# A change to a kernel

A Trainium2 kernel in raw Bass. Each change is traced through the code before it is run; then its result is given, and at the end why.

## The inputs

From the reference program:

~~~python
kernel_name = 'mk_perceiver_d1_seqx_r4_7905e2'
~~~

The reference program's inputs, by name, type and shape:

~~~text
x: float32 [2, 256, 256]
ctx_1024: float32 [2, 4096, 256]
L0_xattn_Wq: float32 [256, 256]
L0_xattn_bq: float32 [256]
L0_xattn_Wk: float32 [256, 256]
L0_xattn_bk: float32 [256]
L0_xattn_Wv: float32 [256, 256]
L0_xattn_bv: float32 [256]
L0_xattn_Wo: float32 [256, 256]
L0_xattn_bo: float32 [256]
L0_attn_W_kv: float32 [256, 64]
L0_attn_g_kv: float32 [64]
L0_attn_W_kdec: float32 [64, 256]
L0_attn_W_vdec: float32 [64, 256]
L0_attn_W_q: float32 [256, 128]
L0_attn_W_qdec: float32 [128, 256]
L0_attn_W_krope: float32 [256, 512]
L0_attn_W_qrope: float32 [128, 512]
L0_attn_W_o: float32 [256, 256]
L0_ffn_router_W: float32 [256, 8]
L0_ffn_router_b: float32 [8]
L0_ffn_W1: float32 [8, 256, 1024]
L0_ffn_b1: float32 [8, 1024]
L0_ffn_W2: float32 [8, 1024, 256]
L0_ffn_b2: float32 [8, 256]
~~~

## The kernel

This version passes the check below. Parts that the changes do not touch are left out, as marked.

~~~python
from contextlib import ExitStack
import numpy as np
import concourse.bass as bass
from concourse import mybir
F32 = mybir.dt.float32
BF16 = mybir.dt.bfloat16
ALU = mybir.AluOpType
ACT = mybir.ActivationFunctionType
AXX = mybir.AxisListType.X
P = 128
B, NQ, C = 2, 256, 256
NKV = 4096
H, D = 16, 16
TOK = B * NQ
TT = TOK // P
KT = C // P
CHUNK = 512
NCHUNK = B * NKV // CHUNK
CT = CHUNK // P
HG = 4
GROUPS = H // HG
NG = B * GROUPS
UNITS = NKV // P
QUARTERS = 4
MAXC = NKV // CHUNK
STACK = 6 * D
LN_EPS = 1e-5
E = 8
F = 1024
FT = F // P
TILES = TOK // P + E - 1
def wait_past(eng, sem, value):
    if not (isinstance(value, int) and value <= 0):
        eng.wait_ge(sem, value)
class Steps:
    def __init__(self, eng, sem):
        self.eng, self.sem, self.n, self.shift = eng, sem, 0, 0
    def mark(self, ins):
        self.n += 1
        ins.then_inc(self.sem, 1)
        return self.n + self.shift
    def link(self, ins):
        self.eng.wait_ge(self.sem, self.mark(ins))
def cross_attention(nc, top, t):
    with ExitStack() as ctx:
        def sb(name, shape, dt=F32):
            return ctx.enter_context(nc.sbuf_tensor(name, shape, dt))
        def ps(name, shape):
            return ctx.enter_context(nc.psum_tensor(name, shape, F32))
        def sem(name):
            return ctx.enter_context(nc.semaphore(name))
        x1, ident, identb = t["x1"], t["ident"], t["identb"]
        k_parts = nc.dram_tensor("k_parts", [NG, 3 * D, HG, NKV], BF16).ap()
        q_stack = nc.dram_tensor("q_stack", [NG, STACK, HG, NQ], BF16).ap()
        Q_ROWS = (0, 0, 0, 1, 1, 2)
        v_rows = nc.dram_tensor("v_rows", [NG, P, UNITS, HG, D + 1], F32).ap()
# ... lines 57 to 109 left out
        s_tc = sem("ctx_transposed_copied")
# ... lines 111 to 131 left out
        LOADS = 9
        HEAD_PAIR = 5
        head_banks = [score_b[:, 0:2, :].rearrange("p a n -> p (a n)"), score_b[:, 2:4, :].rearrange("p a n -> p (a n)")]
        def head_range(n):
            chunks, jobs = NCHUNK - 2 * HEAD_PAIR, HG * 2 * MAXC
            a = n - 2 * HEAD_PAIR
            return jobs * a // chunks, jobs * (a + 1) // chunks
        def free_job(p, base):
            return base + (p - 2 if p >= 3 else {0: -1, 1: 0, 2: -2}[p])
        HEAD_JOBS = HG * 2 * MAXC + 2
        BODY_JOBS = HEAD_JOBS + 1
        FIRST_T, LAST_T = 2, 27
        def max_jobs_at(tile):
            n, span = HG * 2 * MAXC, LAST_T - FIRST_T + 1
            a = n * max(0, min(span, tile - FIRST_T)) // span
            b = n * max(0, min(span, tile - FIRST_T + 1)) // span
            return range(a, b)
        block = ctx.enter_context(nc.Block())
        @block.gpsimd
        def _(eng):
            eng.memset(ident[:, :], 0.0).then_inc(s_pf, len(probs))
            eng.memset(identb[:, :], 0.0).then_inc(s_id, 1)
            eng.wait_ge(s_pf, len(probs))
            eng.wait_ge(s_id, 1)
            for m in (ident, identb):
                eng.affine_select(out=m[:, :], in_=m[:, :], compare_op=ALU.not_equal, fill=1.0,
                                  base=0, pattern=[[-1, P]], channel_multiplier=1).then_inc(s_id, 1)
            eng.wait_ge(s_id, 3)
            for n, v in enumerate(v_out):
                eng.memset(v[:], 1.0).then_inc(s_ones, 1)
                eng.wait_ge(s_ones, n + 1)
            for n, k in enumerate(kst):
                eng.memset(k[STACK:STACK + 2, :, :], 1.0).then_inc(s_ones, 1)
                eng.wait_ge(s_ones, n + 3)
        @block.sync
        def _(sp):
# ... lines 168 to 179 left out
            R = HG * D
# ... lines 181 to 187 left out
            HALF = NKV // CHUNK
# ... lines 189 to 199 left out
            def project(it, b, more):
                for s in range(2):
                    cn = it * 2 + s
                    n = cn + b * HALF
                    if more:
                        sp.wait_ge(s_tp, n + 1)
                        sp.dma_start(ctx_in[s][:], ctx_rows[:, bass.ds(n + 2, 1), :, :].rearrange("p o j c -> p (o j) c")).then_inc(s_ctx[s], 16)
                    store(s, n, b, cn)
            def load_queries(s, i):
                sp.dma_start(qst[s][0:STACK, :, :].rearrange("p j n -> p (j n)"),
                             q_stack[bass.ds(i, 1), :, :, :].rearrange("o p j n -> p (o j n)")).then_inc(s_q[s], 16)
            def load_keys(s, i, q):
                n = NKV // QUARTERS
                row = 0
                for part_rows in (3 * D, 2 * D, D):
                    src = k_parts[bass.ds(i, 1), 0:part_rows, :, q * n:(q + 1) * n].rearrange("o p j n -> p (o j) n")
                    sp.dma_start(kst[s][row:row + part_rows, :, q * n:(q + 1) * n], src).then_inc(s_kq[s][q], 16)
                    row += part_rows
            def load_values(s, i):
                src = v_rows[bass.ds(i, 1), :, :, :, :].rearrange("o p u h e -> p (o u h e)")
                sp.dma_start(vg[s][:].rearrange("p u h e -> p (u h e)"), src).then_inc(s_vg[s], 16)
            with sp.Fori(0, HALF // 2) as it:
                project(it, 0, True)
            sp.wait_ge(s_qst, 16 * 2 * B * len(Q_ROWS))
            for s in range(2):
                sp.wait_ge(s_ks[s], 2 * 16 * (NCHUNK // 4))
# ... lines 226 to 241 left out
            def next_group(s, i):
                for q in range(QUARTERS):
                    if q == QUARTERS - 1:
                        sp.wait_ge(s_sc, (i - 1) * UNITS)
                        load_queries(s, i)
                    sp.wait_ge(s_pf, (i - 2) * UNITS + (len(probs) + (UNITS // QUARTERS) * (q + 1)))
                    load_keys(s, i, q)
                load_values(s, i)
            with sp.Fori(1, NG // 2) as it:
                for s in range(2):
                    next_group(s, it * 2 + s)
            sp.wait_ge(t["s_aw"], 16 * len(t["attn_src"]))
        @block.scalar
        def _(act):
            act.wait_ge(s_var, 1)
            act.activation(sd[:, :, 1], sd[:, :, 0], ACT.Sqrt).then_inc(s_sd, 1)
            def copy_transposed(n, s):
                act.wait_ge(s_tp, n + 1)
                act.activation(ctxT[s][:, 0, :], banks[0][:, :], ACT.Copy).then_inc(s_tc, 1)
            def project(it, more):
                for s in range(2):
                    n = it * 2 + s
                    if more or s == 0:
                        copy_transposed(n + 1, 1 - s)
                    wait_past(act, s_kr, n)
                    for k in range(KT):
                        act.wait_ge(s_kp, n * KT + (k + 1))
                        act.activation(kf[:, k, :], banks[2 + k][:, :], ACT.Identity, bias=bk[:, k:k + 1]).then_inc(s_kf, 1)
                    act.wait_ge(s_kf, n * KT + KT)
                    wait_past(act, s_ks[s], it * 32)
                    act.activation(parts[s][:, :, 0, :], kf[:, :, :], ACT.Copy).then_inc(s_kh, 1)
                    act.wait_ge(s_vp, n + 1)
                    wait_past(act, s_vs[s], it * 16)
                    for g in range(GROUPS):
                        ins = act.activation(v_out[s][:, g, :, :, 0:D],
                                             score_a[:, :, g * HG * D:(g + 1) * HG * D].rearrange("p t (j d) -> p t j d", d=D),
                                             ACT.Copy)
                    ins.then_inc(s_vr, 1)
            act.wait_ge(s_w, LOADS * 16)
            act.wait_ge(s_ones, 4)
            copy_transposed(0, 0)
            project(0, True)
            with act.Fori(1, NCHUNK // 2 - 1) as it:
                project(it, True)
            project(NCHUNK // 2 - 1, False)
            def copy_output(i):
                act.wait_ge(s_pf, (i + 1) * UNITS + len(probs))
                act.activation(acc_s[:], acc, ACT.Copy).then_inc(s_af, 1)
            def probabilities(i, first):
                for u in range(UNITS):
                    n = i * UNITS + u
                    r = u % len(probs)
                    act.wait_ge(s_sc, n + 1)
                    act.wait_ge(s_pf, n + 1)
                    act.activation(probs[r][:].rearrange("p h n -> p (h n)"),
                                   scores[u % 2], ACT.Exp).then_inc(s_ex, 1)
                    if u == 0 and not first:
                        copy_output(i - 1)
            probabilities(0, True)
            with act.Fori(0, (NG - 2) // 2) as it:
                probabilities(it * 2 + 1, False)
                probabilities(it * 2 + 2, False)
            probabilities(NG - 1, False)
            copy_output(NG - 1)
        @block.vector
        def _(dve):
# ... lines 308 to 316 left out
            dve.wait_ge(s_v, last)
            v.tensor_scalar(sd[:, :, 0], mv[:, :, 1], LN_EPS, None, ALU.add).then_inc(s_var, 1)
            for i in range(TT):
                v.tensor_tensor(x1[:, i, :], x[:, i, :], bo[:, :], ALU.add)
            dve.wait_ge(s_sd, 1)
            st.link(v.reciprocal(sd[:, :, 0], sd[:, :, 1]))
            for i in range(TT):
                v.tensor_scalar(xn[:, i, :], x[:, i, :], mv[:, i, 0:1], sd[:, i, 0:1],
                                ALU.subtract, ALU.mult).then_inc(s_xn, 1)
            dve.wait_ge(s_xt, 1)
            for k in range(KT):
                v.tensor_copy(xT[:, k, :], banks[k][:, :]).then_inc(s_xts, 1)
            def split(src, dst, mid_sem, high):
                if high:
                    st.link(v.tensor_copy(dst[:, :, 0, :], src))
                st.link(v.tensor_tensor(rest[:], src, dst[:, :, 0, :], ALU.subtract))
                st.link(v.tensor_copy(dst[:, :, 1, :], rest[:]))
                v.tensor_tensor(dst[:, :, 2, :], rest[:], dst[:, :, 1, :], ALU.subtract).then_inc(mid_sem, 1)
            qf = xn[:].rearrange("p a c -> p (a c)").rearrange("p (k n) -> p k n", k=KT)
            dve.wait_ge(s_qp, 1)
            for k in range(KT):
                v.tensor_scalar(qf[:, k, :], banks[2 + k][:, :], bq[:, k:k + 1], D ** -0.5,
                                ALU.add, ALU.mult).then_inc(s_qf, 1)
            dve.wait_ge(s_qf, KT)
            split(qf, q3, s_qs, True)
            def copy_transposed(n, s):
                dve.wait_ge(s_tp, n + 1)
                v.tensor_copy(ctxT[s][:, 1, :], banks[1][:, :]).then_inc(s_tc, 1)
            def max_job(job, slot, k, c):
                dve.wait_ge(s_job, job + 1)
                v.reduce_max(maxes[:, k, c:c + 1], slot[:, :], AXX).then_inc(s_jd, 1)
            def make_shift(job):
                dve.wait_ge(s_jd, job)
                st.link(v.reduce_max(mrow[:], maxes[:], AXX))
                st.link(v.tensor_scalar(shift[:, :, 0], mrow[:], -1.0, None, ALU.mult))
                v.scalar_tensor_tensor(out=shift[:, :, 1], in0=mrow[:], scalar=-1.0, in1=shift[:, :, 0],
                                       op0=ALU.mult, op1=ALU.subtract).then_inc(s_sh, 1)
            def shift_job(job, slot, s, a):
                dve.wait_ge(s_job, job + 1)
                v.tensor_copy(qst[s][STACK:STACK + 2, 2 * a:2 * a + 2, :].rearrange("p h n -> p (h n)"),
                              slot[STACK:STACK + 2, :]).then_inc(s_jd, 1)
            def out_job(job, slot, i):
                dve.wait_ge(s_job, job + 1)
                dve.wait_ge(s_jd, job)
                rows = slot[:, 0:2 * P].rearrange("p (q j r) -> p q j r", q=2, j=HG)
                st.link(v.reciprocal(recip[:], rows[:, :, :, D]))
                v.tensor_tensor(o[:, :, bass.ds(i, 1), :, :].rearrange("p q o j d -> p q (o j) d"),
                                rows[:, :, :, 0:D], recip[:].unsqueeze(3).to_broadcast([P, 2, HG, D]),
                                ALU.mult).then_inc(s_jd, 1)
            PER_PAIR = 4
            def project(it, more, head=None):
# ... lines 368 to 384 left out
            def head_jobs(n, step):
                a, b = head_range(n)
                lots = [a, min(a + 5, b), min(a + 7, b), min(a + 9, b), b]
                for m in range(lots[step], lots[step + 1]):
                    max_job(m, head_banks[m % 2], m % 8, m // 8)
# ... lines 390 to 402 left out
            PER_LOOP = 6
            def group(slot_of, base, i, s, first, last):
                p = 0
                if not first:
# ... lines 407 to 432 left out
            for k in range(KT):
                v.tensor_scalar(oT[:, k, :], banks[k][:, :], bv[:, k:k + 1], None, ALU.add).then_inc(s_otc, 1)
            dve.wait_ge(s_y, 1)
            for i in range(TT):
                v.tensor_tensor(x1[:, i, :], score_a[:, i, :], x1[:, i, :], ALU.add).then_inc(t["s_x1"], 1)
        @block.tensor
        def _(pe):
# ... lines 440 to 452 left out
            def transposes(n, s, uses):
                pe.wait_ge(s_ctx[s], 16 * (uses + 1))
                wait_past(pe, s_tc, n * KT)
                for k in range(KT):
                    for j in range(CT):
                        mm = pe.transpose(banks[k][:, j * P:(j + 1) * P], ctx_in[s][:, j, k * P:(k + 1) * P], ident[:, :])
                mm.then_inc(s_tp, 1)
            def max_job(free, bank, s, m):
                k, c = m % 8, m // 8
                if free is not None:
                    pe.wait_ge(s_jd, free)
                pe.matmul(bank, qst[s][0:STACK, k // 2, (k % 2) * P:(k % 2 + 1) * P],
                          kst[s][0:STACK, k // 2, c * CHUNK:(c + 1) * CHUNK], start=True, stop=True).then_inc(s_job, 1)
            def project(it, more, head=False):
                for s in range(2):
                    n = it * 2 + s
                    todo = list(range(*head_range(n))) if head else []
                    def head_job():
                        if todo:
                            m = todo.pop(0)
                            if m == 0:
                                pe.wait_ge(s_q[0], 16)
                            if m % 16 == 0:
                                pe.wait_ge(s_kq[0][m // 16], 48)
                            max_job(m - 1 if m >= 2 else None, head_banks[m % 2], 0, m)
                    if more or s == 0:
                        transposes(n + 1, 1 - s, it + s)
                    pe.wait_ge(s_tc, n * KT + KT)
                    wait_past(pe, s_kf, n * KT)
                    for h in range(KT):
# ... lines 483 to 504 left out
            def shift_job(free, slot, a):
                pe.wait_ge(s_jd, free)
                for m in range(4):
                    mm = pe.matmul(slot[STACK:STACK + 2, m * P:(m + 1) * P], shift[:, 4 * a + m, :],
                                   identb[:, :], start=True, stop=True)
                mm.then_inc(s_job, 1)
            def out_job(free, slot, copied):
                pe.wait_ge(s_jd, free)
                pe.wait_ge(s_af, copied)
                for q in range(2):
                    mm = pe.transpose(slot[:, q * P:(q + 1) * P], acc_s[:, q * P:(q + 1) * P], ident[:, :])
                mm.then_inc(s_job, 1)
            def unit_scores(s, n, u):
                if n is not None:
                    pe.wait_ge(s_ex, n - 1)
                for j in range(HG):
                    mm = pe.matmul((score_a, score_b)[u % 2][:, j, :], kst[s][:, j, u * P:(u + 1) * P],
                                   qst[s][:, j, :], start=True, stop=True)
                mm.then_inc(s_sc, 1)
            def unit_values(s, n, u):
                pe.wait_ge(s_ex, n + 1)
                for j in range(HG):
                    mm = pe.matmul(acc[32 * j:32 * j + D + 1, :], vg[s][:, u, j, :], probs[u % len(probs)][:, j, :],
                                   start=(u == 0), stop=(u == UNITS - 1))
                mm.then_inc(s_pf, 1)
            def group(slot_of, base, free, i, s, uses, first, last):
                p = 0
                for u in range(UNITS):
# ... lines 533 to 535 left out
                    elif not last:
                        if u + 2 == UNITS:
                            pe.wait_ge(s_jd, base + p)
                        unit_scores(1 - s, n + 2, u + 2 - UNITS)
                    if u == 0:
# ... lines 541 to 568 left out
            for u in range(2):
                unit_scores(0, None, u)
            group(lambda p: side[(p + 2) % 3], HEAD_JOBS, lambda p: HEAD_JOBS + p - 2, 0, 0, 0, True, False)
            with pe.Fori(0, (NG - 2) // 2) as it:
                base = it * (2 * BODY_JOBS) + 2 * HEAD_JOBS
                group(lambda p: side[p % 3], base, lambda p: free_job(p, base), it * 2 + 1, 1, it, False, False)
                group(lambda p: side[(BODY_JOBS + p) % 3], base + BODY_JOBS, lambda p: base + (BODY_JOBS + p - 2),
                      it * 2 + 2, 0, it + 1, False, False)
            base = 2 * HEAD_JOBS + (NG - 2) * BODY_JOBS
            group(lambda p: side[p % 3], base, lambda p: free_job(p, base), NG - 1, 1, (NG - 2) // 2, False, True)
            out_job(base, side[1], NG)
            pe.wait_ge(s_jd, base + 2)
            for k in range(KT):
                for i in range(TT):
                    b, q = i // 2, i % 2
                    rows = o[:, q, b * GROUPS + 2 * k:b * GROUPS + 2 * k + 2, :, :].rearrange("p g j d -> p (g j d)")
                    mm = pe.transpose(banks[k][:, i * P:(i + 1) * P], rows, ident[:, :])
            mm.then_inc(s_ot, 1)
            pe.wait_ge(s_otc, KT)
            for i in range(TT):
                for k in range(KT):
                    mm = pe.matmul(score_a[:, i, :], oT[:, k, i * P:(i + 1) * P], wo[:, k, :],
                                   start=(k == 0), stop=(k == KT - 1))
            mm.then_inc(s_y, 1)
def latent_attention(nc, t):
    T = NQ
    RQ, RK, RD = 128, 64, 32
    HS = 64
    HD = RD + D
    PAIRS = H // 2
    SCALE = float(1.0 / np.sqrt(np.float32(HD)))
    with ExitStack() as ctx:
        def sb(name, shape, dt=F32):
            return ctx.enter_context(nc.sbuf_tensor(name, shape, dt))
        def sem(name):
            return ctx.enter_context(nc.semaphore(name))
        units = [(b, q, g) for b in range(B) for g in range(H // HG) for q in range(2)]
        x1, ident = t["x1"], t["ident"]
        w = t["attn_w"]
        stats = sb("a_stats", [P, TT, 6])
        mv = sb("a_mv", [P, TT, 2])
        sd = sb("a_sd", [P, TT, 2])
        xn = sb("a_xn", [P, TT, C])
        xT = sb("a_xT", [P, KT, TOK])
        qcT = sb("qcT", [RQ, TOK])
        kv = sb("kv", [P, TT, RK])
        kv2 = sb("kv2", [P, TT, RK])
        ms = sb("ms", [P, TT])
        rms = sb("rms", [P, TT])
        kvT = sb("kvT", [RK, TOK])
        rot = sb("rot", [P, 2, H, RD])
        q_rows = sb("q_rows", [P, TT, H, HS])
        k_rows = sb("k_rows", [P, TT, H, HS])
        v_rows = sb("va_rows", [P, TT, C])
        qT = sb("qT", [P, PAIRS, TOK])
        kT = sb("kT", [P, PAIRS, TOK])
        mask = sb("mask", [P, 2, T])
        zeros = sb("zeros", [P, C])
        sm = [sb(f"sm{i}", [P, HG, T]) for i in range(2)]
        pr = [sb(f"pr{i}", [P, HG, T]) for i in range(2)]
        prT = [sb(f"prT{i}", [P, HG, 2, P]) for i in range(2)]
        top = sb("a_top", [P, 2, HG])
        ntop = sb("a_ntop", [P, 2, HG])
        total = sb("a_total", [P, len(units), HG])
        rtot = sb("a_rtot", [P, len(units), HG])
        at = xn
        atT = xT
        pairs = [ctx.enter_context(nc.psum_tensor(f"a_bank{i}", [P, 2, 512], F32)) for i in range(4)]
        vbank = [pairs[i // 2][:, i % 2, :] for i in range(4)]
        abank = [pairs[2 + i // 2][:, i % 2, :] for i in range(4)]
        s_st = sem("a_steps")
        s_var = sem("a_variance_ready")
        s_sd = sem("a_deviation_ready")
        s_xn = sem("a_normed_ready")
        s_vw = sem("a_vector_bank_written")
        s_vr = sem("a_vector_bank_read")
        s_aw = sem("a_scalar_bank_written")
        s_ar = sem("a_scalar_bank_read")
        s_ms = sem("a_mean_square_ready")
        s_rms = sem("a_rms_ready")
        s_kvn = sem("a_latent_normed")
        s_pad = sem("a_padding_ready")
        s_qr = sem("a_query_rotated")
        s_qr2 = sem("a_query_content_copied")
        s_kr = sem("a_key_rotated")
        s_s = sem("a_scores_ready")
        s_sm = sem("a_scores_masked")
        s_nt = sem("a_maxima_ready")
        s_p = sem("a_probs_ready")
        s_t = sem("a_probs_transposed")
        s_tc = sem("a_probs_transposed_copied")
        s_o = sem("a_output_ready")
        s_on = sem("a_output_normed")
        s_ot = sem("a_out_transposed")
        s_otc = sem("a_out_transposed_copied")
        s_y = sem("a_out_product")
        NU = len(units)
        block = ctx.enter_context(nc.Block())
        @block.sync
        def _(sp):
            for dst, src in t["ffn_small"]:
                sp.dma_start(dst, src).then_inc(t["s_fw"], 16)
            for e in range(E):
                sp.dma_start(t["b2"][:, e, :], t["b2_in"][e, :].partition_broadcast(P)).then_inc(t["s_fw"], 16)
                sp.dma_start(t["w2"][:, e * FT:(e + 1) * FT, :], t["w2_in"][e, :, :].rearrange("(f p) c -> p f c", p=P)).then_inc(t["s_fw"], 16)
            sp.wait_ge(s_pad, 5)
            sp.dma_start(t["slots"].rearrange("(t p) c -> p t c", p=P),
                         zeros[:].unsqueeze(1).to_broadcast([P, TILES, C])).then_inc(t["s_zero"], 16)
            sp.wait_ge(t["s_fw"], 16 * t["n_fw"])
            sp.wait_ge(t["s_zero"], 16)
        @block.gpsimd
        def _(eng):
            eng.memset(q_rows[:], 0.0).then_inc(s_pad, 1)
            eng.memset(k_rows[:], 0.0).then_inc(s_pad, 1)
            eng.memset(mask[:], 0.0).then_inc(s_pad, 1)
            eng.wait_ge(s_pad, 3)
            eng.affine_select(out=mask[:], in_=mask[:], compare_op=ALU.is_ge, fill=-3.0e38,
                              base=0, pattern=[[P, 2], [-1, T]], channel_multiplier=1).then_inc(s_pad, 1)
            eng.memset(zeros[:], 0.0).then_inc(s_pad, 1)
        @block.vector
        def _(dve):
            st = Steps(dve, s_st)
            v = nc.vector
            job = [0]
            def vjob():
                job[0] += 1
                dve.wait_ge(s_vw, job[0])
                return vbank[(job[0] - 1) % 4]
            for i in range(TT):
                last = st.mark(v.bn_stats(stats[:, i, :], x1[:, i, :]))
            dve.wait_ge(s_st, last)
            for i in range(TT):
                last = st.mark(v.bn_aggr(mv[:, i, :], stats[:, i, :]))
            dve.wait_ge(s_st, last)
            v.tensor_scalar(sd[:, :, 0], mv[:, :, 1], LN_EPS, None, ALU.add).then_inc(s_var, 1)
            dve.wait_ge(s_sd, 1)
            st.link(v.reciprocal(sd[:, :, 0], sd[:, :, 1]))
            for i in range(TT):
                v.tensor_scalar(xn[:, i, :], x1[:, i, :], mv[:, i, 0:1], sd[:, i, 0:1],
                                ALU.subtract, ALU.mult).then_inc(s_xn, 1)
            for k in range(KT):
                v.tensor_copy(xT[:, k, :], vjob()).then_inc(s_vr, 1)
            bank = vjob()
            v.tensor_copy(kv[:].rearrange("p a c -> p (a c)"), bank[:, 0:TT * RK]).then_inc(s_vr, 1)
            dve.wait_ge(s_vr, job[0])
            st.link(v.tensor_tensor(kv2[:], kv[:], kv[:], ALU.mult))
            st.link(v.reduce_sum(ms[:], kv2[:], AXX))
            v.tensor_scalar(rms[:], ms[:], 1.0 / RK, 1e-6, ALU.mult, ALU.add).then_inc(s_ms, 1)
            dve.wait_ge(s_pad, 4)
            def rotate(rows, i, done):
                bank = vjob().rearrange("p (h d) -> p h d", d=RD)
                cos = w["cos"][:, i % 2, :].unsqueeze(1)
                sin = w["sin"][:, i % 2, :].unsqueeze(1)
                h2 = RD // 2
                if job[0] > 4:
                    dve.wait_ge(s_st, st.n)
                a = st.mark(v.tensor_tensor(rot[:, 0, :, :], bank, cos.to_broadcast([P, H, RD]), ALU.mult))
                v.tensor_tensor(rot[:, 1, :, 0:h2], bank[:, :, h2:RD], sin[:, :, 0:h2].to_broadcast([P, H, h2]), ALU.mult).then_inc(s_st, 1)
                st.n += 1
                v.tensor_tensor(rot[:, 1, :, h2:RD], bank[:, :, 0:h2], sin[:, :, h2:RD].to_broadcast([P, H, h2]), ALU.mult).then_inc(s_vr, 1)
                dve.wait_ge(s_vr, job[0])
                dve.wait_ge(s_st, st.n)
                v.tensor_tensor(rows[:, i, :, 0:RD], rot[:, 0, :, :], rot[:, 1, :, :], ALU.add).then_inc(done, 1)
                dve.wait_ge(done, i + 1)
            for i in range(TT):
                rotate(k_rows, i, s_kr)
            dve.wait_ge(s_rms, 1)
            st.link(v.reciprocal(ms[:], rms[:]))
            v.tensor_tensor(kv2[:], kv[:], ms[:].unsqueeze(2).to_broadcast([P, TT, RK]), ALU.mult).then_inc(s_kvn, 1)
            for i in range(TT):
                rotate(q_rows, i, s_qr)
            bank = vjob()
            v.tensor_scalar(kvT[:], bank[0:RK, :], w["g"][:, 0:1], None, ALU.mult).then_inc(s_vr, 1)
            for i in range(TT):
                for h in range(2):
                    v.tensor_copy(qT[:, 4 * h:4 * h + 4, i * P:(i + 1) * P],
                                  vjob().rearrange("p (a n) -> p a n", a=4)).then_inc(s_vr, 1)
            def maxima(u):
                b, q, g = units[u]
                n = P * (q + 1)
                dve.wait_ge(s_s, u + 1)
                if u >= 2:
                    dve.wait_ge(s_p, u - 1)
                rows = pairs[u % 2][:].rearrange("p a (c n) -> p c a n", c=2)
                masks = mask[:, q, 0:n].unsqueeze(1).unsqueeze(1).to_broadcast([P, 2, 2, n])
                v.tensor_tensor(sm[u % 2][:].rearrange("p (c a) n -> p c a n", c=2)[:, :, :, 0:n], rows[:, :, :, 0:n],
                                masks, ALU.add).then_inc(s_sm, 1)
                dve.wait_ge(s_sm, u + 1)
                st.link(v.reduce_max(top[:, u % 2, :], sm[u % 2][:, :, 0:n], AXX))
                v.tensor_scalar(ntop[:, u % 2, :], top[:, u % 2, :], -SCALE, None, ALU.mult).then_inc(s_nt, 1)
            def norm(u):
                b, q, g = units[u]
                dve.wait_ge(s_o, u + 1)
                st.link(v.reciprocal(rtot[:, u, :], total[:, u, :]))
                i = 2 * b + q
                v.tensor_tensor(at[:, i, g * HG * D:(g + 1) * HG * D].rearrange("p (j d) -> p j d", d=D),
                                abank[2 + u % 2][:, 0:HG * D].rearrange("p (j d) -> p j d", d=D),
                                rtot[:, u, :].unsqueeze(2).to_broadcast([P, HG, D]), ALU.mult).then_inc(s_on, 1)
            maxima(0)
            maxima(1)
            for u in range(NU):
                norm(u)
                if u + 2 < NU:
                    maxima(u + 2)
            dve.wait_ge(s_ot, 1)
            for k in range(KT):
                v.tensor_copy(atT[:, k, :], vbank[k]).then_inc(s_otc, 1)
            dve.wait_ge(s_y, 1)
            for i in range(TT):
                v.tensor_tensor(x1[:, i, :], pairs[1 + i // 2][:].rearrange("p a c -> p (a c)")[:, (i % 2) * C:(i % 2 + 1) * C],
                                x1[:, i, :], ALU.add).then_inc(t["s_x2"], 1)
        @block.scalar
        def _(act):
            job = [0]
            def ajob():
                job[0] += 1
                act.wait_ge(s_aw, job[0])
                return abank[(job[0] - 1) % 4]
            act.wait_ge(s_var, 1)
            act.activation(sd[:, :, 1], sd[:, :, 0], ACT.Sqrt).then_inc(s_sd, 1)
            act.activation(qcT[:], ajob(), ACT.Copy).then_inc(s_ar, 1)
            act.wait_ge(s_ms, 1)
            act.activation(rms[:], rms[:], ACT.Sqrt).then_inc(s_rms, 1)
            act.wait_ge(s_pad, 4)
            for i in range(TT):
                bank = ajob()
                act.activation(q_rows[:, i, :, RD:HD], bank[:, 0:C].rearrange("p (h d) -> p h d", d=D), ACT.Copy).then_inc(s_qr2, 1)
                act.activation(k_rows[:, i, :, RD:HD], bank[:, C:2 * C].rearrange("p (h d) -> p h d", d=D), ACT.Copy).then_inc(s_ar, 1)
                act.activation(v_rows[:, i, :], ajob()[:, 0:C], ACT.Copy).then_inc(s_ar, 1)
            for i in range(TT):
                for h in range(2):
                    act.activation(kT[:, 4 * h:4 * h + 4, i * P:(i + 1) * P],
                                   ajob().rearrange("p (a n) -> p a n", a=4), ACT.Copy).then_inc(s_ar, 1)
            def probabilities(u):
                b, q, g = units[u]
                n = P * (q + 1)
                act.wait_ge(s_nt, u + 1)
                if u >= 2:
                    act.wait_ge(s_t, u - 1)
                for j in range(HG):
                    ins = act.activation(pr[u % 2][:, j, 0:n], sm[u % 2][:, j, 0:n], ACT.Exp, bias=ntop[:, u % 2, j:j + 1],
                                         scale=SCALE, accum_out=total[:, u, j:j + 1])
                ins.then_inc(s_p, 1)
            def copy_probs(u):
                b, q, g = units[u]
                act.wait_ge(s_t, u + 1)
                if u >= 2:
                    act.wait_ge(s_o, u - 1)
                act.activation(prT[u % 2][:, :, 0:q + 1, :],
                               pairs[2][:].rearrange("p a c -> p (a c)").rearrange("p (j k n) -> p j k n", j=HG, k=2)[:, :, 0:q + 1, :],
                               ACT.Copy).then_inc(s_tc, 1)
            probabilities(0)
            for u in range(NU):
                if u + 1 < NU:
                    probabilities(u + 1)
                copy_probs(u)
        @block.tensor
        def _(pe):
            nv, na = [0], [0]
            def vring():
                nv[0] += 1
                if nv[0] > 4:
                    pe.wait_ge(s_vr, nv[0] - 4)
                return vbank[(nv[0] - 1) % 4]
            def aring():
                na[0] += 1
                if na[0] > 4:
                    pe.wait_ge(s_ar, na[0] - 4)
                return abank[(na[0] - 1) % 4]
            pe.wait_ge(s_xn, TT)
            for k in range(KT):
                bank = vring()
                for i in range(TT):
                    mm = pe.transpose(bank[:, i * P:(i + 1) * P], xn[:, i, k * P:(k + 1) * P], ident[:, :])
                mm.then_inc(s_vw, 1)
            pe.wait_ge(s_vr, KT)
# ... lines 845 to 860 left out
            for i in range(TT):
                pe.matmul(vring(), qcT[:, i * P:(i + 1) * P], w["wqr"][:, :], start=True, stop=True).then_inc(s_vw, 1)
            pe.wait_ge(s_kvn, 1)
            bank = vring()
            for i in range(TT):
                mm = pe.transpose(bank[0:RK, i * P:(i + 1) * P], kv2[:, i, :], ident[:, :])
            mm.then_inc(s_vw, 1)
            pe.wait_ge(s_vr, nv[0])
            for i in range(TT):
                bank = aring()
                pe.matmul(bank[:, 0:C], qcT[:, i * P:(i + 1) * P], w["wqd"][:, :], start=True, stop=True)
                pe.matmul(bank[:, C:2 * C], kvT[:, i * P:(i + 1) * P], w["wkd"][:, :], start=True, stop=True).then_inc(s_aw, 1)
                pe.matmul(aring()[:, 0:C], kvT[:, i * P:(i + 1) * P], w["wvd"][:, :], start=True, stop=True).then_inc(s_aw, 1)
            for i in range(TT):
                pe.wait_ge(s_qr, i + 1)
                pe.wait_ge(s_kr, i + 1)
                pe.wait_ge(s_qr2, i + 1)
                pe.wait_ge(s_ar, 3 + 2 * i)
                for h in range(2):
                    for rows, ring, s in ((q_rows, vring, s_vw), (k_rows, aring, s_aw)):
                        bank = ring()
                        for a in range(4):
                            c = 2 * (4 * h + a)
                            mm = pe.transpose(bank[:, a * P:(a + 1) * P],
                                              rows[:, i, c:c + 2, :].rearrange("p h d -> p (h d)"), ident[:, :])
                        mm.then_inc(s, 1)
            pe.wait_ge(s_vr, nv[0])
            pe.wait_ge(s_ar, na[0])
            def unit_scores(u):
                b, q, g = units[u]
                n = P * (q + 1)
                i = 2 * b + q
                if u >= 2:
                    pe.wait_ge(s_sm, u - 1)
                for j in range(HG):
                    h = g * HG + j
                    r = HS * (h % 2)
                    mm = pe.matmul(pairs[u % 2][:, j % 2, (j // 2) * T:(j // 2) * T + n],
                                   qT[r:r + HD, h // 2, i * P:(i + 1) * P], kT[r:r + HD, h // 2, b * T:b * T + n],
                                   start=True, stop=True)
                mm.then_inc(s_s, 1)
            def unit_transposes(u):
                b, q, g = units[u]
                pe.wait_ge(s_p, u + 1)
                if u >= 1:
                    pe.wait_ge(s_tc, u)
                for j in range(HG):
                    for k in range(q + 1):
                        c = (2 * j + k) * P
                        mm = pe.transpose(pairs[2][:].rearrange("p a c -> p (a c)")[:, c:c + P],
                                          pr[u % 2][:, j, k * P:(k + 1) * P], ident[:, :])
                mm.then_inc(s_t, 1)
            def unit_values(u):
                b, q, g = units[u]
                pe.wait_ge(s_tc, u + 1)
                if u >= 2:
                    pe.wait_ge(s_on, u - 1)
                for j in range(HG):
                    for k in range(q + 1):
                        h = g * HG + j
                        mm = pe.matmul(abank[2 + u % 2][:, j * D:(j + 1) * D], prT[u % 2][:, j, k, :],
                                       v_rows[:, 2 * b + k, h * D:(h + 1) * D], start=(k == 0), stop=(k == q))
                mm.then_inc(s_o, 1)
            unit_scores(0)
            unit_scores(1)
            unit_transposes(0)
            for u in range(NU):
                if u + 2 < NU:
                    unit_scores(u + 2)
                if u + 1 < NU:
                    unit_transposes(u + 1)
                unit_values(u)
            pe.wait_ge(s_on, NU)
            for k in range(KT):
                for i in range(TT):
                    mm = pe.transpose(vbank[k][:, i * P:(i + 1) * P], at[:, i, k * P:(k + 1) * P], ident[:, :])
            mm.then_inc(s_ot, 1)
            pe.wait_ge(s_otc, KT)
            for i in range(TT):
                for k in range(KT):
                    mm = pe.matmul(pairs[1 + i // 2][:].rearrange("p a c -> p (a c)")[:, (i % 2) * C:(i % 2 + 1) * C],
                                   atT[:, k, i * P:(i + 1) * P], w["wo"][:, k, :], start=(k == 0), stop=(k == KT - 1))
            mm.then_inc(s_y, 1)
def expert_layer(nc, t, out):
    with ExitStack() as ctx:
        def sb(name, shape, dt=F32):
            return ctx.enter_context(nc.sbuf_tensor(name, shape, dt))
        def ps(name, shape):
            return ctx.enter_context(nc.psum_tensor(name, shape, F32))
        def sem(name):
            return ctx.enter_context(nc.semaphore(name))
        x2, ident, w2, b1, b2, rw, rb, cst = (t[n] for n in ("x1", "ident", "w2", "b1", "b2", "rw", "rb", "cst"))
        slots, y_slots = t["slots"], nc.dram_tensor("y_slots", [TILES * P, C], F32).ap()
        stats = sb("f_stats", [P, TT, 6])
# ... lines 955 to 972 left out
        before = sb("before", [P, E, E])
# ... lines 974 to 987 left out
        bank = [ps(f"f_bank{i}", [P, 512]) for i in range(2)]
# ... lines 989 to 1018 left out
        def expert_of(eng, tile):
            return eng.value_load(expert_i[0:1, bass.ds(tile, 1)], min_val=0, max_val=E - 1)
        @block.gpsimd
        def _(eng):
            eng.memset(onesb[:], 1.0).then_inc(s_tri, 1)
            eng.wait_ge(s_tri, 1)
            eng.affine_select(out=upper[:], in_=onesb[:], compare_op=ALU.is_gt, fill=0.0,
                              base=0, pattern=[[1, P]], channel_multiplier=-1).then_inc(s_tri, 1)
            eng.wait_ge(s_slot, 1)
            eng.wait_ge(t["s_zero"], 16)
            for i in range(TT):
                eng.indirect_dma_start(slots, bass.IndirectOffsetOnAxis(ap=slot_u[:, i:i + 1], axis=0), xn[:, i, :], None).then_inc(s_sc, 16)
            for i in range(2):
                eng.wait_ge(s_yo[i], 16 * ((TILES + 1 - i) // 2))
            for i in range(TT):
                eng.indirect_dma_start(yg[:, i, :], None, y_slots, bass.IndirectOffsetOnAxis(ap=slot_u[:, i:i + 1], axis=0)).then_inc(s_yg, 16)
        @block.sync
        def _(sp):
            def load_w1(s, tile):
                e = expert_of(sp, tile)
                sp.dma_start(w1[s][:], t["w1_in"][bass.ds(e, 1), :, :].rearrange("o (k p) n -> p (o k) n", p=P)).then_inc(s_w1[s], 16)
            def store(s, tile):
                sp.wait_ge(s_ys, tile + 1)
                sp.dma_start(y_slots[bass.ds(tile * P, P), :], ys[s][:]).then_inc(s_yo[s], 16)
            sp.wait_ge(s_te, 1)
            for i in range(2):
                load_w1(i, i)
            sp.wait_ge(s_sc, 16 * TT)
            sp.dma_start(xs[:], slots.rearrange("(t p) c -> p t c", p=P)).then_inc(s_xs, 16)
            with sp.Fori(0, (TILES - 3) // 2) as it:
                for s in range(2):
                    tile = it * 2 + s
                    sp.wait_ge(s_h, tile + 1)
                    load_w1(s, tile + 2)
                    store(s, tile)
            sp.wait_ge(s_h, TILES - 2)
            load_w1(0, TILES - 1)
            for n in range(TILES - 3, TILES):
                store(n % 2, n)
            sp.wait_ge(s_f, TT)
            sp.dma_start(out.rearrange("b (q p) c -> p (b q) c", p=P), x2[:]).then_inc(s_out, 16)
            sp.wait_ge(s_out, 16)
        @block.vector
        def _(dve):
# ... lines 1063 to 1069 left out
            dve.wait_ge(s_st, last)
            v.tensor_scalar(sd[:, :, 0], mv[:, :, 1], LN_EPS, None, ALU.add).then_inc(s_var, 1)
            dve.wait_ge(s_sd, 1)
            st.link(v.reciprocal(sd[:, :, 0], sd[:, :, 1]))
            for i in range(TT):
                v.tensor_scalar(xn[:, i, :], x2[:, i, :], mv[:, i, 0:1], sd[:, i, 0:1],
                                ALU.subtract, ALU.mult).then_inc(s_xn, 1)
            dve.wait_ge(s_xt, 1)
            for k in range(KT):
# ... lines 1079 to 1118 left out
            def tile_rows(s, tile, used):
                e = expert_of(dve, tile)
                dve.wait_ge(s_y, tile + 1)
                wait_past(dve, s_yo[s], 16 * used)
                v.tensor_tensor(ys[s][:].unsqueeze(1), yp[s][:].unsqueeze(1), b2[:, bass.ds(e, 1), :], ALU.add).then_inc(s_ys, 1)
            dve.wait_ge(s_te, 1)
            for s in range(2):
# ... lines 1126 to 1131 left out
            for i in range(TT):
                v.scalar_tensor_tensor(out=x2[:, i, :], in0=yg[:, i, :], scalar=gate[:, i:i + 1], in1=x2[:, i, :],
                                       op0=ALU.mult, op1=ALU.add).then_inc(s_f, 1)
        @block.scalar
        def _(act):
            act.wait_ge(s_var, 1)
            act.activation(sd[:, :, 1], sd[:, :, 0], ACT.Sqrt).then_inc(s_sd, 1)
            act.wait_ge(s_ls, 1)
            act.activation(ex[:], less[:], ACT.Exp).then_inc(s_ex, 1)
            def hidden(s, tile):
                e = expert_of(act, tile)
                act.wait_ge(s_h, tile + 1)
                for f in range(FT):
                    act.activation(hT[s][:, f, :], hp[s][:, f, :], ACT.Relu,
                                   bias=b1[:, bass.ds(e * FT + f, 1)]).then_inc(s_hr, 1)
            act.wait_ge(s_te, 1)
            with act.Fori(0, (TILES - 1) // 2) as it:
                for s in range(2):
                    hidden(s, it * 2 + s)
            hidden(0, TILES - 1)
        @block.tensor
        def _(pe):
# ... lines 1154 to 1184 left out
            def hidden(s, tile, uses):
                pe.wait_ge(s_w1[s], 16 * (uses + 1))
                wait_past(pe, s_hr, (tile - 1) * FT)
                for f in range(FT):
                    for k in range(KT):
                        mm = pe.matmul(hp[s][:, f, :], w1[s][:, k, f * P:(f + 1) * P],
                                       xsT[:, bass.ds(tile, 1), k, :].rearrange("p o n -> p (o n)"),
                                       start=(k == 0), stop=(k == KT - 1))
                mm.then_inc(s_h, 1)
            def rows(s, tile):
                e = expert_of(pe, tile)
                if not isinstance(tile, int) or tile >= 2:
                    pe.wait_ge(s_ys, tile - 1)
                for f in range(FT):
                    pe.wait_ge(s_hr, tile * FT + (f + 1))
                    mm = pe.matmul(yp[s][:], hT[s][:, f, :], w2[:, bass.ds(e * FT + f, 1), :].rearrange("p o c -> p (o c)"),
                                   start=(f == 0), stop=(f == FT - 1))
                mm.then_inc(s_y, 1)
# ... lines 1203 to 1214 left out
def build(nc, a, out):
    with ExitStack() as ctx:
        def sb(name, shape, dt=F32):
            return ctx.enter_context(nc.sbuf_tensor(name, shape, dt))
        t = {"x1": sb("x1", [P, TT, C]), "ident": sb("ident", [P, P]), "identb": sb("identb", [P, P], BF16),
             "s_x1": ctx.enter_context(nc.semaphore("x1_ready")),
             "s_x2": ctx.enter_context(nc.semaphore("x2_ready")),
             "s_aw": ctx.enter_context(nc.semaphore("attention_weights_in")),
# ... lines 1223 to 1234 left out
        at = 0
# ... lines 1236 to 1245 left out
        t["s_fw"] = ctx.enter_context(nc.semaphore("expert_weights_in"))
        t["s_zero"] = ctx.enter_context(nc.semaphore("slots_zeroed"))
        t["n_fw"] = len(small) + 2 * E
        t["slots"] = nc.dram_tensor("slots", [TILES * P, C], F32).ap()
# ... lines 1250 to 1254 left out
TABLES = (("fall", E), ("fill", TT), ("lower", E * E), ("tile", TILES))
def routing_tables():
    return np.concatenate([np.arange(E, 0, -1), np.arange(TT) * P, np.tril(np.ones((E, E)), -1).ravel(),
                           np.arange(TILES)]).astype(np.float32)
def rope_tables():
    dim = 32
    inv_freq = 1.0 / 10000.0 ** (np.arange(0, dim, 2, dtype=np.float32) / dim)
    freqs = np.outer(np.arange(NQ, dtype=np.float32), inv_freq)
    cos, sin = np.cos(freqs), np.sin(freqs)
    lay = lambda a: np.ascontiguousarray(a.reshape(2, P, dim).transpose(1, 0, 2).astype(np.float32))
    return lay(np.concatenate([cos, cos], -1)), lay(np.concatenate([-sin, sin], -1))
_TRANSPOSED = ("L0_xattn_Wq", "L0_xattn_Wk", "L0_xattn_Wv", "L0_xattn_Wo")
_BY_CHANNEL = ("L0_xattn_bq", "L0_xattn_bk", "L0_xattn_bv")
_BY_GROUP = ("L0_xattn_Wq", "L0_xattn_bq", "L0_xattn_Wk", "L0_xattn_bk")
_INS = ["x", "ctx_1024", "L0_xattn_Wq", "L0_xattn_bq", "L0_xattn_Wk", "L0_xattn_bk", "L0_xattn_Wv", "L0_xattn_bv",
# ... lines 1270 to 1272 left out
def kernel(**inputs):
# ... lines 1274 to 1277 left out
    for name in _INS:
# ... lines 1279 to 1287 left out
        aps[name] = nc.dram_tensor("in_" + name, arr.shape, mybir.dt.from_np(arr.dtype), kind="ExternalInput").ap()
    for name, arr in zip(("cos", "sin", "tables"), (*rope_tables(), routing_tables())):
        arrays["in_" + name] = arr
        aps[name] = nc.dram_tensor("in_" + name, arr.shape, F32, kind="ExternalInput").ap()
    out = nc.dram_tensor("out_0", (B, NQ, C), F32, kind="ExternalOutput").ap()
# ... lines 1293 to 1296 left out
~~~

## The check

Each version is built for the chip and then run in the instruction-level simulator with its race detector on. The run must end, and the outputs must be finite and agree with the reference within bounds. A version can fail by a data race, a semaphore race, a deadlock, NaN or inf, wrong values, a read of memory that it has not written, or a refusal by the build. The simulator fills memory that was never written with NaN and refuses most reads of bytes that still belong to an earlier tile. The race detector takes semaphore waits and drains, with what follows from them, as order. Queue order serves between TensorE's matmuls and transposes, except in the row-tile case below; on another engine it does not order a compute instruction's write after an earlier compute instruction's read, whatever the distance. It also counts as data races, when nothing orders them, two engines on one PSUM bank and 32-partition quadrant, reads included; two matmuls from different row tiles of one tiling mode into one bank and quadrant; and two Pool instructions in which different Q7 cores both read or both write the same 16 partitions, the cores being counted from each operand's start partition. A wait on an engine's compute instruction covers its earlier compute instructions. Most reads of SBUF or PSUM bytes last written under another tensor's name are refused, padding included.

## Change 1, to the kernel above

~~~diff
--- before.py
+++ after.py
@@ -603,7 +603,7 @@
         def sem(name):
             return ctx.enter_context(nc.semaphore(name))
         units = [(b, q, g) for b in range(B) for g in range(H // HG) for q in range(2)]
-        x1, ident = t["x1"], t["ident"]
+        x1, ident, identb = t["x1"], t["ident"], t["identb"]
         w = t["attn_w"]
         stats = sb("a_stats", [P, TT, 6])
         mv = sb("a_mv", [P, TT, 2])
@@ -622,15 +622,14 @@
         v_rows = sb("va_rows", [P, TT, C])
         qT = sb("qT", [P, PAIRS, TOK])
         kT = sb("kT", [P, PAIRS, TOK])
-        mask = sb("mask", [P, 2, T])
+        diag = sb("diag", [P, P], BF16)
         zeros = sb("zeros", [P, C])
-        sm = [sb(f"sm{i}", [P, HG, T]) for i in range(2)]
         pr = [sb(f"pr{i}", [P, HG, T]) for i in range(2)]
         prT = [sb(f"prT{i}", [P, HG, 2, P]) for i in range(2)]
         top = sb("a_top", [P, 2, HG])
         ntop = sb("a_ntop", [P, 2, HG])
-        total = sb("a_total", [P, len(units), HG])
-        rtot = sb("a_rtot", [P, len(units), HG])
+        total = sb("a_total", [P, TT, H])
+        rtot = sb("a_rtot", [P, TT, H])
         at = xn
         atT = xT
         pairs = [ctx.enter_context(nc.psum_tensor(f"a_bank{i}", [P, 2, 512], F32)) for i in range(4)]
@@ -652,7 +651,6 @@
         s_qr2 = sem("a_query_content_copied")
         s_kr = sem("a_key_rotated")
         s_s = sem("a_scores_ready")
-        s_sm = sem("a_scores_masked")
         s_nt = sem("a_maxima_ready")
         s_p = sem("a_probs_ready")
         s_t = sem("a_probs_transposed")
@@ -680,10 +678,10 @@
         def _(eng):
             eng.memset(q_rows[:], 0.0).then_inc(s_pad, 1)
             eng.memset(k_rows[:], 0.0).then_inc(s_pad, 1)
-            eng.memset(mask[:], 0.0).then_inc(s_pad, 1)
+            eng.memset(diag[:], 0.0).then_inc(s_pad, 1)
             eng.wait_ge(s_pad, 3)
-            eng.affine_select(out=mask[:], in_=mask[:], compare_op=ALU.is_ge, fill=-3.0e38,
-                              base=0, pattern=[[P, 2], [-1, T]], channel_multiplier=1).then_inc(s_pad, 1)
+            eng.affine_select(out=diag[:], in_=diag[:], compare_op=ALU.is_ge, fill=-3.0e38,
+                              base=0, pattern=[[-1, P]], channel_multiplier=1).then_inc(s_pad, 1)
             eng.memset(zeros[:], 0.0).then_inc(s_pad, 1)
         @block.vector
         def _(dve):
@@ -750,26 +748,32 @@
                 if u >= 2:
                     dve.wait_ge(s_p, u - 1)
                 rows = pairs[u % 2][:].rearrange("p a (c n) -> p c a n", c=2)
-                masks = mask[:, q, 0:n].unsqueeze(1).unsqueeze(1).to_broadcast([P, 2, 2, n])
-                v.tensor_tensor(sm[u % 2][:].rearrange("p (c a) n -> p c a n", c=2)[:, :, :, 0:n], rows[:, :, :, 0:n],
-                                masks, ALU.add).then_inc(s_sm, 1)
-                dve.wait_ge(s_sm, u + 1)
-                st.link(v.reduce_max(top[:, u % 2, :], sm[u % 2][:, :, 0:n], AXX))
+                st.link(v.reduce_max(top[:, u % 2, :].rearrange("p (c a) -> p c a", a=2), rows[:, :, :, 0:n], AXX))
                 v.tensor_scalar(ntop[:, u % 2, :], top[:, u % 2, :], -SCALE, None, ALU.mult).then_inc(s_nt, 1)
-            def norm(u):
+            def copy_probs(u):
                 b, q, g = units[u]
-                dve.wait_ge(s_o, u + 1)
-                st.link(v.reciprocal(rtot[:, u, :], total[:, u, :]))
-                i = 2 * b + q
-                v.tensor_tensor(at[:, i, g * HG * D:(g + 1) * HG * D].rearrange("p (j d) -> p j d", d=D),
-                                abank[2 + u % 2][:, 0:HG * D].rearrange("p (j d) -> p j d", d=D),
-                                rtot[:, u, :].unsqueeze(2).to_broadcast([P, HG, D]), ALU.mult).then_inc(s_on, 1)
+                dve.wait_ge(s_t, u + 1)
+                if u >= 2:
+                    dve.wait_ge(s_o, u - 1)
+                v.tensor_copy(prT[u % 2][:, :, 0:q + 1, :],
+                              pairs[2][:].rearrange("p a c -> p (a c)").rearrange("p (j k n) -> p j k n", j=HG, k=2)[:, :, 0:q + 1, :]).then_inc(s_tc, 1)
+            def norm(b):
+                dve.wait_ge(s_o, (b + 1) * (NU // B))
+                st.link(v.reciprocal(rtot[:, 2 * b:2 * b + 2, :], total[:, 2 * b:2 * b + 2, :]))
+                for q in range(2):
+                    i = 2 * b + q
+                    v.tensor_tensor(at[:, i, :].rearrange("p (h d) -> p h d", d=D),
+                                    pairs[3][:, b, q * C:(q + 1) * C].rearrange("p (h d) -> p h d", d=D),
+                                    rtot[:, i, :].unsqueeze(2).to_broadcast([P, H, D]), ALU.mult).then_inc(s_on, 1)
             maxima(0)
             maxima(1)
             for u in range(NU):
-                norm(u)
+                copy_probs(u)
                 if u + 2 < NU:
                     maxima(u + 2)
+                if u == NU // B + 2:
+                    norm(0)
+            norm(1)
             dve.wait_ge(s_ot, 1)
             for k in range(KT):
                 v.tensor_copy(atT[:, k, :], vbank[k]).then_inc(s_otc, 1)
@@ -799,29 +803,18 @@
                 for h in range(2):
                     act.activation(kT[:, 4 * h:4 * h + 4, i * P:(i + 1) * P],
                                    ajob().rearrange("p (a n) -> p a n", a=4), ACT.Copy).then_inc(s_ar, 1)
-            def probabilities(u):
+            for u in range(NU):
                 b, q, g = units[u]
                 n = P * (q + 1)
                 act.wait_ge(s_nt, u + 1)
                 if u >= 2:
                     act.wait_ge(s_t, u - 1)
                 for j in range(HG):
-                    ins = act.activation(pr[u % 2][:, j, 0:n], sm[u % 2][:, j, 0:n], ACT.Exp, bias=ntop[:, u % 2, j:j + 1],
-                                         scale=SCALE, accum_out=total[:, u, j:j + 1])
+                    h = g * HG + j
+                    c = (j // 2) * T
+                    ins = act.activation(pr[u % 2][:, j, 0:n], pairs[u % 2][:, j % 2, c:c + n], ACT.Exp, bias=ntop[:, u % 2, j:j + 1],
+                                         scale=SCALE, accum_out=total[:, 2 * b + q, h:h + 1])
                 ins.then_inc(s_p, 1)
-            def copy_probs(u):
-                b, q, g = units[u]
-                act.wait_ge(s_t, u + 1)
-                if u >= 2:
-                    act.wait_ge(s_o, u - 1)
-                act.activation(prT[u % 2][:, :, 0:q + 1, :],
-                               pairs[2][:].rearrange("p a c -> p (a c)").rearrange("p (j k n) -> p j k n", j=HG, k=2)[:, :, 0:q + 1, :],
-                               ACT.Copy).then_inc(s_tc, 1)
-            probabilities(0)
-            for u in range(NU):
-                if u + 1 < NU:
-                    probabilities(u + 1)
-                copy_probs(u)
         @block.tensor
         def _(pe):
             nv, na = [0], [0]
@@ -891,13 +884,15 @@
                 n = P * (q + 1)
                 i = 2 * b + q
                 if u >= 2:
-                    pe.wait_ge(s_sm, u - 1)
+                    pe.wait_ge(s_p, u - 1)
                 for j in range(HG):
                     h = g * HG + j
                     r = HS * (h % 2)
-                    mm = pe.matmul(pairs[u % 2][:, j % 2, (j // 2) * T:(j // 2) * T + n],
-                                   qT[r:r + HD, h // 2, i * P:(i + 1) * P], kT[r:r + HD, h // 2, b * T:b * T + n],
-                                   start=True, stop=True)
+                    pe.matmul(pairs[u % 2][:, j % 2, (j // 2) * T:(j // 2) * T + n],
+                              qT[r:r + HD, h // 2, i * P:(i + 1) * P], kT[r:r + HD, h // 2, b * T:b * T + n],
+                              start=True, stop=False)
+                    c = (j // 2) * T + q * P
+                    mm = pe.matmul(pairs[u % 2][:, j % 2, c:c + P], identb[:, :], diag[:], start=False, stop=True)
                 mm.then_inc(s_s, 1)
             def unit_transposes(u):
                 b, q, g = units[u]
@@ -913,12 +908,10 @@
             def unit_values(u):
                 b, q, g = units[u]
                 pe.wait_ge(s_tc, u + 1)
-                if u >= 2:
-                    pe.wait_ge(s_on, u - 1)
                 for j in range(HG):
                     for k in range(q + 1):
                         h = g * HG + j
-                        mm = pe.matmul(abank[2 + u % 2][:, j * D:(j + 1) * D], prT[u % 2][:, j, k, :],
+                        mm = pe.matmul(pairs[3][:, b, q * C + h * D:q * C + (h + 1) * D], prT[u % 2][:, j, k, :],
                                        v_rows[:, 2 * b + k, h * D:(h + 1) * D], start=(k == 0), stop=(k == q))
                 mm.then_inc(s_o, 1)
             unit_scores(0)
@@ -930,7 +923,7 @@
                 if u + 1 < NU:
                     unit_transposes(u + 1)
                 unit_values(u)
-            pe.wait_ge(s_on, NU)
+            pe.wait_ge(s_on, TT)
             for k in range(KT):
                 for i in range(TT):
                     mm = pe.transpose(vbank[k][:, i * P:(i + 1) * P], at[:, i, k * P:(k + 1) * P], ident[:, :])
~~~

### Trace

1. The hunks in order.
   - Names: `identb` is taken from `t`.
   - Buffers: `mask` becomes `diag` [128,128] BF16, `sm` goes, and `total` and `rtot` become [P, TT, H].
   - Semaphore `s_sm` goes.
   - Pool: memset and `affine_select` now work on `diag`.
   - Vector: `maxima` reduces straight from PSUM, `copy_probs` moves here from Scalar, and `norm` runs per batch from `pairs[3]`.
   - Scalar: Exp reads PSUM `pairs[u % 2]`; the copies leave.
   - Tensor: `unit_scores` waits on `s_p` and adds a mask matmul; `unit_values` loses its `s_on` wait and writes `pairs[3][:, b, ...]`; the last wait is `s_on` >= TT.

2. New names. `build` prints `"identb": sb("identb", [P, P], BF16)` in `t`. Its writers are the Pool memset and `affine_select` of `cross_attention`, whose block ends before this one begins. The name and bytes are the same, so the read is legal.
   `diag` is filled by `eng.memset(diag[:], 0.0)` (`s_pad` 3), then by `affine_select` after `eng.wait_ge(s_pad, 3)` (`s_pad` 4). Tensor has no direct wait on `s_pad`. Does one follow? Vector runs `dve.wait_ge(s_pad, 4)` before the first `rotate`, whose last instruction increments `done`; Tensor runs `pe.wait_ge(s_kr, i + 1)` before its row transposes, all ahead of `unit_scores(0)`. Value 4 comes from the select and 5 from `zeros`, which is behind it on the same queue. The chain Pool, Vector, Tensor orders the read.

3. Mask values. The select keeps 0 where p - n >= 0 and otherwise fills -3.0e38, inside bf16 range. The product `identb.T @ diag` gives `diag[m, n]`: one term is 1 times the value, the others are zeros, all finite.
   For q=0, n=128 and c=(j//2)*256, so the block is the whole row. For q=1, n=256 and c=(j//2)*256+128, so keys 0..127 stay open and the second block is triangular. The old mask kept P*q + p - n >= 0, which is the same set. Score plus -3e38 stays finite, and Exp with scale 1/sqrt(48) and a small bias gives 0. The diagonal is always kept, so a row maximum is a real score.

4. Accumulation bits. For unit 0, j=0 writes bank 0 columns 0:128 with `start=True, stop=False`, then the mask matmul adds to columns 0:128 with `start=False`. j=1 does the same in bank 1. j=2 writes bank 0 columns 256:384 with `start=True`, which clears all the bits of bank 0. Does that harm j=0? Its mask matmul was issued earlier, and nothing adds to it later. For q=1, the matmul with `stop=True` does not write columns 0:128; the Trainium skill's PSUM page says that on hardware `last_mm` has no observable effect and that hardware allows a synchronised read in mid-group, which speaks for the chip and not for the simulator. Operand types are fp32 for one matmul and bf16 for both operands of the other, with an fp32 destination.

5. Row tiles. `qT[r:r+HD]` has 48 rows at r=0 or r=64, and r follows h%2 = j%2, so each bank still sees one such row tile. The mask matmul uses all 128 rows. Is that a second row tile in the same bank and quadrant? The check counts different row tiles of one tiling mode. A full-height matmul is another mode, and its rows include those of either small tile, so it is not a disjoint tile running beside it. TensorE matmuls start and complete in program order by the TensorE page. The combination is the least certain place, yet nothing printed puts two tiles of one mode in a bank.

6. `maxima`. `rows` is [P, c=2, a=2, n], where a is the bank and c the half. The score of head j sits in bank j%2, half j//2, so j = 2c + a, and `top` viewed as "(c a)" matches. The single tensor input is PSUM and the output is SBUF fp32. `st.link` orders the following `tensor_scalar`. Reuse at u=2: `dve.wait_ge(s_p, 1)` follows Exp of unit 0, which waited for `s_nt` 1, so both the old reader of `top` and the reader of `ntop` are done.

7. The score banks. Vector reads `pairs[u % 2]` and Scalar reads it after `act.wait_ge(s_nt, u + 1)`, that is, after the reduction finished. Could Tensor overwrite it early? `unit_scores(2)` needs `s_p` >= 1, the last Exp of unit 0, and so on to `unit_scores(15)` with `s_p` >= 14. While Scalar reads unit u, Vector may read unit u+1, which lies in the other pair. No two engines meet in one bank.

8. Scalar. `pr[u % 2]` is rewritten at u=2 after `s_t` >= 1, when the transposes of unit 0 have read it. `total[:, 2*b+q, h:h+1]` is a distinct column for each unit and head: 4*16 = 64 columns, as before. Each Exp reads one bank.

9. `copy_probs` on Vector waits `s_t` >= u+1, and from u=2 `s_o` >= u-1, so `prT[u % 2]` has been read by `unit_values(u-2)`. Tensor's `unit_transposes(u)` waits `s_tc` >= u before rewriting `pairs[2]`. The view (j k n) agrees with c=(2j+k)*P, and only blocks 0..q, which are written, get copied. Scalar's earlier use of `pairs[2]` ended at `pe.wait_ge(s_ar, na[0])`.

10. Is there a cycle, now that Vector does both jobs? Vector order: maxima 0, 1, copy 0, maxima 2, copy 1, maxima 3.
    - First trip: Tensor issues scores 0, scores 1, transposes 0 (`s_p` 1), scores 2 (`s_p` 1), transposes 1 (`s_p` 2, `s_tc` 1), values 0. Copy 0 needs only `s_t` 1. Maxima 2 needs `s_s` 3 and `s_p` 1.
    - Next: transposes 2 needs `s_p` 3, from maxima 2, and `s_tc` 2, from copy 1, which needs `s_t` 2. Both precede it.
    - Middle, u=10: copy 10 needs `s_t` 11 and `s_o` 9. Transposes 10 come before values 9 in Tensor's order, and values 8 before that. Maxima 12 needs scores 12, issued before transposes 11 and gated by `s_p` 11. `norm(0)` then needs `s_o` 8, already passed.
    - Last: copy 15 needs `s_t` 16 and `s_o` 14; values 15 needs `s_tc` 16; `norm(1)` needs `s_o` 16. Every wait points to an earlier event.

11. Output bank. `pairs[3][:, b, q*256 + h*16 ...]` ends at column 512, one full bank. Each j has its k loop complete before the next `start=True`, so clearing bits does no harm. Does dropping the `s_on` wait expose a reuse? Every unit writes its own columns, so there is none. `norm(0)` reads bank 0 after `s_o` >= 8, at u=10; units 0..7 are exactly b=0, and units 8..15 write bank 1. `norm(1)` reads bank 1 after all sixteen.

12. `norm` data. `total` is ordered through `s_o`, `s_tc`, `s_t` and `s_p`. `rtot` is linked before use. The PSUM input is one of two operands, the other being SBUF. `at[:, i, :]` gets all 16 heads in (h d) order, as the columns of `pairs[3]` do. `s_on` totals 2+2 = 4 = TT, matching `pe.wait_ge(s_on, TT)`. The later writes to `pairs[0]`, `pairs[1]` and `pairs[2]` come after that wait, which follows every Exp and every copy.

13. Removed waits. `s_sm` has no printed user left, and `mask` and `sm` have none either. Lines 845 to 860 and part of `build` are not printed and are not judged. SBUF shrinks.

14. Weighing: no fault was followed to a failure. The riskiest new access is the full-height mask matmul into a bank just written by a 64-row tile. It closes on program order in one queue and on there being one small tile per bank, with `r = HS * (h % 2)` and bank `j % 2`. The forecast is a pass.

Verdict before the run: it passes the check (chance of passing: 82 in 100).

### Result

The version passed the check.

## Why change 1 passed

A near version failed with a data race:

~~~text
PsumBankConflict: PSUM bank conflict (core 0): DVE READ(a_bank3) and the earlier PE WRITE(a_bank3) both use PSUM bank 6, partitions 0-31, and nothing orders them: the earlier instruction is PE instruction #3338 and engine DVE is only synchronized with PE instructions through #3326.
Prior Instruction I-5692 :  PE Matmult out=[dt.float32@a_bank3_set+368:[[1024, 128], [1, 16]]] in=[dt.float32@va_rows_set+624:[[1024, 128], [1, 16]], dt.float32@prT0_set+768:[[1024, 128], [1, 128]]] start_tensor_calc=True stop_tensor_calc=True tile_size=(128, 128) tile_position=(0, 0)  update:S[a_output_ready]++1
[cut]
~~~

From that version to this one:

~~~diff
--- before.py
+++ after.py
@@ -764,5 +764,5 @@
                     i = 2 * b + q
                     v.tensor_tensor(at[:, i, :].rearrange("p (h d) -> p h d", d=D),
-                                    pairs[3][:, q, b * C:(b + 1) * C].rearrange("p (h d) -> p h d", d=D),
+                                    pairs[3][:, b, q * C:(q + 1) * C].rearrange("p (h d) -> p h d", d=D),
                                     rtot[:, i, :].unsqueeze(2).to_broadcast([P, H, D]), ALU.mult).then_inc(s_on, 1)
             maxima(0)
@@ -912,5 +912,5 @@
                     for k in range(q + 1):
                         h = g * HG + j
-                        mm = pe.matmul(pairs[3][:, q, b * C + h * D:b * C + (h + 1) * D], prT[u % 2][:, j, k, :],
+                        mm = pe.matmul(pairs[3][:, b, q * C + h * D:q * C + (h + 1) * D], prT[u % 2][:, j, k, :],
                                        v_rows[:, 2 * b + k, h * D:(h + 1) * D], start=(k == 0), stop=(k == q))
                 mm.then_inc(s_o, 1)
~~~

The riskiest place is the output bank. `norm(0)` now reads `pairs[3]` while `unit_values` of the second batch still runs, since `norm(0)` sits at `u == NU // B + 2`, u=10, and `unit_values` no longer waits on `s_on`. Vector has then waited for `s_o` >= 9, in `copy_probs(10)`, and for `s_s` >= 13, in `maxima(12)`, which Tensor issues after values 9; values of unit 10 may be running.

What keeps it right is `pairs[3][:, b, q * C + h * D:...]`: units 0 to 7 write bank 0 of the pair, units 8 to 15 bank 1. `norm(0)` reads bank 0 after `s_o` >= 8; `norm(1)` reads bank 1 after `s_o` >= 16.

The near version indexed `pairs[3][:, q, b * C + ...]`, so each bank held both batches. Its message names a DVE read of `a_bank3` against a PE write at offset 368 from `prT0_set`. In that layout 368 = 256 + 112: batch 1, head 7, so b=1, g=1, and the bank is q=0: unit 10, with Vector synchronized only through an earlier PE instruction. The columns differ, the bank does not.

The deciding rule, two engines unordered on one bank and quadrant, is in the message and in the Trainium skill's PSUM page, which calls it a hardware error.

The trace in hindsight. The forecast was right. Step 11 decided it: "units 0..7 are exactly b=0, and units 8..15 write bank 1". It closed the near version's fault, though step 14 ranked the mask matmul above it as riskiest.

Step 5's "its rows include those of either small tile" and another tiling mode lean on the check's wording; the pass settles that for the simulator only. Step 5 also says "each bank still sees one such row tile", which holds: r and the bank both follow j%2.

Step 8 says of the Exp totals "4*16 = 64 columns, as before"; the count is right, TT*H = 64 and 16*4 = 64, so the number stands.

To carry over. When a wait between a PSUM reader and later matmuls is dropped, check that the later matmuls write another bank or another 32-partition quadrant, not merely other columns, for every unit that can still run.
